# A change to a kernel

A Trainium2 kernel in raw Bass. Each change is traced through the code before it is run; then its result is given, and at the end why.

## The kernel

This version passes the check below. Parts that the changes do not touch are left out, as marked.

~~~python
from contextlib import ExitStack
import numpy as np
import concourse.bass as bass
from concourse import mybir
F32, BF16 = mybir.dt.float32, mybir.dt.bfloat16
I32, U32, U8 = mybir.dt.int32, mybir.dt.uint32, mybir.dt.uint8
ALU = mybir.AluOpType
ACT = mybir.ActivationFunctionType
AX = mybir.AxisListType.X
B, S, D = 16, 128, 128
GB = 4
NG, GT = B // GB, GB * S
A0, E0 = 32, 16
H, DH = 16, 8
HQ = 4
NQ = H // HQ
# ... lines 17 to 23 stand in the diff
TWO_PI_PARTS = (6.28125, 0.0019340515136718750, 1.2556659146e-06)
ROUNDER = 12582912.0
SETUP_ID2 = 11
# ... lines 27 to 33 stand in the diff
    eng.wait_ge(sem, value)
def after_start(eng, sem, value):
    if not (isinstance(value, int) and value <= 0):
        eng.wait_ge(sem, value)
class Chain:
    def __init__(self, eng, sem, base=0):
        self.eng, self.sem, self.base, self.n = eng, sem, base, 0
    def did(self, ins):
        ins.then_inc(self.sem, 1)
        self.n += 1
    def join(self):
        self.eng.wait_ge(self.sem, self.base + self.n)
    def join_apart(self, met, met_value):
        wait_apart(self.eng, self.sem, self.base + self.n, met, met_value)
    def step(self, ins):
        self.did(ins)
        self.join()
# ... lines 51 to 54 left out
def build(nc, ctx, dram, out):
    def sb(name, shape, dt=F32):
        return ctx.enter_context(nc.sbuf_tensor(name, shape, dt))
    def sem(name):
        return ctx.enter_context(nc.semaphore(name))
    x_in = sb("x_in", [S, B, D])
    x2 = x_in
    l0_area = sb("l0_area", [128, 8192])
    xT = l0_area[:, 0:2048]
    hT = l0_area[0:A0, 2048:4096]
    eT = l0_area[0:A0 + 1, 4096:6144]
    x1 = l0_area[:, 6144:8192].rearrange("p (b d) -> p b d", b=B)
    w1e = l0_area[:, 0:4096].rearrange("p (e f) -> p e f", e=E3)
    w2e = l0_area[:, 4096:8192].rearrange("p (e c d) -> p e c d", e=E3, c=FC)
    xn1 = sb("xn1", [S, B, D])
# ... lines 70 to 73 left out
    biasx = sb("biasx", [S, GB, H, S])
    stack_area = sb("stack_area", [128, 2 * 2 * H * GT], BF16)
    qst = stack_area[:, 0:2 * H * GT].rearrange("p (r h t) -> p r h t", r=2, h=H)
    kst = stack_area[:, 2 * H * GT:].rearrange("p (r h t) -> p r h t", r=2, h=H)
# ... lines 78 to 83 left out
    combT = ff_area[0:E3, 12800:13312]
    xs_slot = ff_area[:, 13312:13824].rearrange("p (b d) -> p b d", b=GB)
# ... lines 86 to 100 stand in the diff
    wsel = sb("wsel", [A0, B, A0])
    yT = [sb(f"yT{p}", [D, GB, S]) for p in range(2)]
# ... lines 103 to 109 stand in the diff
    mres = sb("mres", [S, H])
# ... lines 111 to 113 left out
    ctxn = sb("ctxn", [S, D])
    ctx2T = sb("ctx2T", [D, S])
# ... lines 116 to 130 stand in the diff
    domb = sb("domb", [A0, B])
# ... lines 132 to 146 stand in the diff
    top = sb("top", [S, GB, 8])
    topi = sb("topi", [S, GB, 8], U32)
    topf = sb("topf", [S, GB, 8])
    gate = sb("gate", [S, 4, GB])
# ... lines 151 to 157 stand in the diff
        return ps[:, n, :].rearrange("p (a b) -> p a b", a=4)
# ... lines 159 to 171 stand in the diff
    setup_pe = sem("setup_pe")
    setup_a = sem("setup_a")
    xT_psum, xT_ready = sem("xT_psum"), sem("xT_ready")
    down_psum, gelu_ready = sem("down_psum"), sem("gelu_ready")
    exp_psum, eT_ready = sem("exp_psum"), sem("eT_ready")
    up_psum, up_read = sem("up_psum"), sem("up_read")
# ... lines 178 to 187 stand in the diff
    pv_done, ctxs_ready, ctxn_psum, ctxn_ready = (sem("pv_done"), sem("ctxs_ready"), sem("ctxn_psum"),
                                                  sem("ctxn_ready"))
    ctx2_psum, ctx2_ready, wo_psum, x2_ready = sem("ctx2_psum"), sem("ctx2_ready"), sem("wo_psum"), sem("x2_ready")
    l_act, den_v = sem("l_act"), sem("den_v")
# ... lines 192 to 202 left out
    e_logit, e_top, e_gate, e_comb, e_combT, e_cT, e_b2, e_acc = (
        sem(n) for n in ("e_logit", "e_top", "e_gate", "e_comb", "e_combT", "e_cT", "e_b2", "e_acc"))
# ... lines 205 to 242 stand in the diff
            for which, st_, pcs in ((0, qst, Q_PIECES), (1, kst, K_PIECES)):
                for c, p in enumerate(pcs):
                    sp.dma_start(st_[DH * c:DH * c + DH, par, :, :],
                                 scr[which, p, :, bass.ts(g, GT)].rearrange("(h r) t -> r h t", r=DH)
                                 ).then_inc(stack_in, 16)
        for g in range(NG):
            for which in range(2):
                store_pieces(g, which)
            if g == 0:
                sp.wait_ge(memsets, 2)
                sp.wait_ge(pieces_out[0], 16)
                sp.wait_ge(pieces_out[1], 16)
                load_stack(0, 0)
        sp.wait_ge(pieces_out[0], 16 * NG)
        sp.wait_ge(pieces_out[1], 16 * NG)
        def load_group(g):
            if not (isinstance(g, int) and g == 1):
                sp.wait_ge(scores_ready, (g - 1) * GB * NQ)
            sp.wait_ge(stack_in, g * 12 * 16)
            load_stack(g, g % 2)
            for j in range(GB):
                sp.wait_ge(xt_ready, ((g - 1) * GB + j + 1) * NQ)
# ... lines 265 to 282 left out
        def refill(g):
            for j in range(GB):
                wait_apart(sp, wo2_psum, (g - 1) * GB + j + 1, setup_v, SETUP_ID2)
                load_l2(g * GB + j, j)
            wait_apart(sp, x4_ready, g, setup_v, SETUP_ID2)
# ... lines 288 to 290 left out
        def store(g):
            sp.wait_ge(m_acc, (g + 1) * E3 * GB)
            sp.dma_start(out_rows[:, bass.ts(g, GB), :], x4[:, bass.ts(g, GB), :]).then_inc(stored, 16)
# ... lines 294 to 299 left out
        sp.wait_ge(stored, 16 * NG)
    @block.tensor
# ... lines 302 to 339 stand in the diff
            for j in range(GB):
# ... lines 341 to 355 stand in the diff
            for j in range(GB):
# ... lines 357 to 362 stand in the diff
                pe.wait_ge(yT_ready, g - 1)
# ... lines 364 to 368 left out
            for which, w in ((0, w_q), (1, w_k)):
                if g >= 1:
                    pe.wait_ge(qkf_ready, 2 * g - 1 + which)
                mm(ps[:, 2 + which, :], w[:, :], y).then_inc(qk_psum, 1)
            if g == 0:
                pe.wait_ge(up_read, NG)
            if g >= 2:
                pe.wait_ge(vy_read, g - 1)
            for j in range(GB):
                bank = 4 + 2 * (g % 2) + j // 2
# ... lines 379 to 398 stand in the diff
            for i in range(HQ):
                pe.matmul(bank4(2 + q % 2)[:, i, :], biasx[:, j, q * HQ + i, :], ident[:, :], start=(i == 0),
# ... lines 401 to 405 left out
        def values(t, j, q):
            pe.wait_ge(exp_ready, NQ * t + q + 1)
            if q == 0:
                pe.wait_ge(vaug_ready, t + 1)
# ... lines 410 to 430 left out
        def attend(t, g, j, first, last):
# ... lines 432 to 454 left out
            values(t, j, 1)
# ... lines 456 to 462 stand in the diff
        for q in range(NQ):
# ... lines 464 to 475 left out
        pe.wait_ge(exp_ready, NQ * B)
# ... lines 477 to 613 left out
    @block.scalar
# ... lines 615 to 643 stand in the diff
            act.wait_ge(yT_psum, g + 1)
            if g >= 2:
                act.wait_ge(vy_psum, g - 1)
            for j in range(GB):
                b = g * GB + j
                ins = affine(yT[g % 2][:, j, :], bank4(g % 2)[:, j, :], ada[:, 0, b:b + 1], ada[:, 1, b:b + 1])
            ins.then_inc(yT_ready, 1)
# ... lines 651 to 657 stand in the diff
            if not (isinstance(t, int) and t == 0):
                act.wait_ge(ctxn_psum, t)
            act.activation(ctxs[:, :, :], bank4(4), ACT.Copy).then_inc(ctxs_ready, 1)
        def context_turned(t):
# ... lines 662 to 664 left out
            act.activation(ctx2T[:, :], ps[:, 7, 0:128], ACT.Copy).then_inc(ctx2_ready, 1)
        def exponent(t, q):
            act.wait_ge(xt_ready, NQ * t + q + 1)
            if not (isinstance(t, int) and 4 * t + q < 2):
                act.wait_ge(pv_done, NQ * t + q - 1)
            act.activation(pT[q % 2], bank4(2 + q % 2), ACT.Exp).then_inc(exp_ready, 1)
        def attend(t, first):
# ... lines 672 to 674 left out
            if not first:
                act.wait_ge(xt_ready, NQ * t)
            act.activation(mT[:, :], ps[:, 5, 0:64].bitcast(BF16), ACT.Copy).then_inc(mT_ready, 1)
# ... lines 678 to 698 left out
        def ff_hidden(n, chunks):
            for c in chunks:
                act.wait_ge(w1_psum, FC * n + c + 1)
                act.activation(ff1T[:, c, :], ps[:, 4 + c % 2, :], ACT.Gelu_apprx_sigmoid,
                               bias=col(C_B1 + c)).then_inc(ff_ready, 1)
# ... lines 704 to 706 left out
        def l2_hidden(n, j):
# ... lines 708 to 710 left out
            for c in range(FC):
                ins = act.activation(h2T[j % 2][:, c, :], bank4(4 + j % 2)[:, c, :], ACT.Gelu,
                                     bias=bi2[:, c, bass.ds(n * GB + j, 1)])
# ... lines 714 to 723 left out
        def hidden(m, e):
            after_start(act, m_w2, m * E3 + e - 1)
            for c in range(FC):
                act.wait_ge(m_w1, FC * (m * E3 + e) + c + 1)
                act.activation(ffT[e % 2][:, c, :], ps[:, c % 2, :], ACT.Relu,
                               bias=b1e[:, e * FC + c:e * FC + c + 1]).then_inc(m_hid, 1)
# ... lines 730 to 761 left out
    def rsqrt(ch, v, var, eps, n):
# ... lines 763 to 766 left out
        for _ in range(3):
            ch.step(v.tensor_tensor(a, y, y, ALU.mult))
            ch.step(v.scalar_tensor_tensor(out=a, in0=a, scalar=-0.5, in1=ve, op0=ALU.mult, op1=ALU.mult))
            ch.step(v.scalar_tensor_tensor(out=y, in0=a, scalar=1.5, in1=y, op0=ALU.add, op1=ALU.mult))
# ... lines 771 to 777 stand in the diff
        rsqrt(ch, v, mv[:, 0:n, 1], eps, n)
    def apply_norm(v, o, i, j):
        return v.tensor_scalar(o, i, mv[:, j, 0:1], rs[:, 3, j:j + 1], ALU.subtract, ALU.mult)
# ... lines 781 to 787 stand in the diff
        ch.did(v.tensor_scalar(idf[:, 7, :], id0, -float(E0), None, ALU.add))
        ch.did(v.tensor_scalar(tmp[:, 0, :], tim, 40.0, FREQ, ALU.mult, ALU.mult))
# ... lines 790 to 812 left out
        v.wait_ge(setup_pe, 1)
        ch.did(v.tensor_copy(wsel[:, :, :], ps[0:A0, 4, :].rearrange("p (o b) -> p b o", o=A0)))
# ... lines 815 to 886 stand in the diff
                                                 -3.0e38, ALU.add, ALU.max, mx[:, j % 2, h:h + 1])
# ... lines 888 to 890 left out
            v.wait_ge(scores_read, NQ * (t + 1))
# ... lines 892 to 894 left out
            v.tensor_scalar(mp[:, 0:16], m, -1.0, None, ALU.mult).then_inc(att_v, 1)
            v.wait_ge(att_v, n + 1)
            v.scalar_tensor_tensor(out=mres[:, :], in0=m, scalar=-1.0, in1=mp[:, 0:16], op0=ALU.mult,
                                   op1=ALU.subtract).then_inc(att_v, 1)
# ... lines 899 to 901 left out
            v.tensor_tensor(mp[:, 32:48], mres[:, :], mp[:, 16:32], ALU.subtract).then_inc(mp_ready, 1)
# ... lines 903 to 929 left out
        for first, count in ((0, GB), (GB, B - GB)):
# ... lines 931 to 939 left out
        fc.step(v.scalar_tensor_tensor(out=sty[:, 0, :], in0=sty[:, 2, :], scalar=0.0, in1=sty[:, 3, :],
                                       op0=ALU.max, op1=ALU.add))
# ... lines 942 to 946 left out
        def norm4(sc, n):
# ... lines 948 to 958 left out
            v.tensor_tensor(x4[:, bass.ts(n, GB), :], r3, rows2[:, :, 2, :], ALU.add).then_inc(x4_ready, 1)
# ... lines 960 to 969 left out
        def token_norm(sc, n):
            v.wait_ge(e_hl, n + 1)
            norm_stats(sc, v, lambda j: hl[:, j, :], 1e-8)
            sl = bass.ts(n, GB)
# ... lines 974 to 976 left out
            for j in range(GB):
                ins = v.tensor_scalar(hfs[:, j, :], hl[:, j, :], rs[:, 3, j:j + 1], rs[:, 2, j:j + 1], ALU.mult, ALU.add)
                if j < GB - 1:
# ... lines 980 to 989 stand in the diff
            sc.did(v.tensor_copy(topf[:, :, :], topi[:, :, :]))
            v.tensor_tensor(gate[:, 0, :], top[:, :, 1], top[:, :, 0], ALU.subtract).then_inc(e_top, 1)
# ... lines 992 to 1001 left out
            v.tensor_tensor(combs[:, :, :], combs[:, :, :], comb2[:, :, :], ALU.add).then_inc(e_comb, 1)
            v.wait_ge(e_comb, n + 1)
            sc.step(v.tensor_copy(comb[:, bass.ts(n, GB), :], combs[:, :, :]))
        def add_bias(n):
            v.wait_ge(e_b2, n + 1)
            v.tensor_tensor(x4[:, bass.ts(n, GB), :], bank4(7), x4[:, bass.ts(n, GB), :], ALU.add).then_inc(e_acc, 1)
            v.wait_ge(e_acc, n + 1)
        def add_expert(m, e):
            v.wait_ge(m_w2, m * E3 + e + 1)
# ... lines 1011 to 1042 left out
        sc = Chain(v, side_v)
# ... lines 1044 to 1052 left out
    @block.gpsimd
    def _(pool):
# ... lines 1055 to 1109 stand in the diff
            pool.wait_ge(xs_ready, 1 if isinstance(n, int) and n == 0 else 2)
            pool.tensor_tensor(x2[:, bass.ts(n, GB), :], x2[:, bass.ts(n, GB), :],
                               rows[:, 4:5, :].to_broadcast([S, GB, D]), ALU.add).then_inc(x2b_ready, 1)
            pool.wait_ge(x2b_ready, n + 1)
        def keep_columns(n):
            pool.wait_ge(e_hfs, n + 1)
            pool.tensor_copy(hcols[:, bass.ts(n, GT)].rearrange("p (b s) -> p b s", b=GB), hfs).then_inc(e_hcols, 1)
# ... lines 1117 to 1121 left out
        with pool.Fori(2, NG) as n:
            pool.wait_ge(xs_psum, n)
            pool.tensor_copy(xs_slot, xs1[:, bass.ts(n, GB), :]).then_inc(xs_staged, 1)
# ... lines 1125 to 1131 stand in the diff
    from concourse.bass_utils import run_bass_kernel_spmd
    def arr(name):
        return np.asarray(inputs[name])
    def column(v):
        n = v.shape[0]
        if n > 128:
            return v.reshape(-1, 128).T
# ... lines 1139 to 1144 stand in the diff
    cc = np.zeros((128, 32), np.float32)
    cc[:, 0] = np.arange(128)
    cc[:, 1] = np.concatenate([freq, freq])
    cc[half:, 2] = np.float32(np.pi / 2)
# ... lines 1149 to 1184 stand in the diff
        a = np.ascontiguousarray(a)
# ... lines 1186 to 1190 left out
~~~

## The check

Each version is built for the chip and then run in the instruction-level simulator with its race detector on. The run must end, and the outputs must be finite and agree with the reference within bounds. A version can fail by a data race, a semaphore race, a deadlock, NaN or inf, wrong values, a read of memory that it has not written, or a refusal by the build. The simulator fills memory that was never written with NaN and refuses most reads of bytes that still belong to an earlier tile.

## Change 1, to the kernel above

~~~diff
--- before.py
+++ after.py
@@ -17,7 +17,9 @@
 FF, FC = 512, 4
 E2, E3 = 8, 8
 SUB, SE = 32, 64
+N_CONST, N_EARLY, N_WEIGHT = 200, 1632, 1832
 CW = 32
+C_VECTORS = 14
 MASKED = -1.0e30
 Q_PIECES = (0, 0, 1, 1, 0, 2)
 K_PIECES = (0, 1, 0, 1, 2, 0)
@@ -27,7 +29,7 @@
 SETUP_ONEHOT = 14
 SETUP_ANGLE = 22
 SETUP_WSEL = 24
-SETUP_ADA = 29
+SETUP_ADA = 28
 def wait_apart(eng, sem, value, met, met_value):
     value = value if isinstance(value, int) else eng.to_reg(value)
     eng.wait_ge(met, met_value)
@@ -86,15 +88,9 @@
     w2slot = [biasx[:, j, 0:8, :].rearrange("p a b -> p (a b)") for j in range(GB)]
     rows2 = biasx[:, :, 8:11, :]
     early = y_rows[:, :, :].rearrange("p b d -> p (b d)")
-    bi_sb = early[0:E2, 0:512]
-    w_h1 = early[0:SE, 512:640]
-    w_h2 = early[:, 640:768]
-    w_s1 = early[:, 768:832]
-    w_s2 = early[0:64, 832:1088]
-    sel_small = early[0:SUB, 1088:1216]
-    w_down = early[:, 1216:1248]
-    w_up = early[0:A0 + 1, 1248:1376]
-    w_ada = early[:, 1376:1632]
+    w_down, w_up, sel_small = early[:, 0:32], early[0:A0 + 1, 32:160], early[0:SUB, 160:288]
+    bi_sb, w_h1, w_h2 = early[0:E2, 288:800], early[0:SE, 800:928], early[:, 928:1056]
+    w_s1, w_s2, w_ada = early[:, 1056:1120], early[0:64, 1120:1376], early[:, 1376:1632]
     p_area = sb("p_area", [128, 1024])
     pT = [p_area[:, 512 * p:512 * p + 512].rearrange("p (h q) -> p h q", h=HQ) for p in range(2)]
     ew0 = p_area[0:E0 + 1, :]
@@ -103,7 +99,7 @@
     qkf = [sb(f"qkf{p}", [D, GT]) for p in range(2)]
     pieces = [sb(f"pieces{p}", [D, 3, GT], BF16) for p in range(2)]
     vaug = [sb(f"vaug{p}", [S, H, CW]) for p in range(2)]
-    mneg = [sb(f"mneg{p}", [S, S], BF16) for p in range(2)]
+    mneg = sb("mneg", [S, S])
     mask = sb("mask", [S, B, S], U8)
     msel = sb("msel", [128, H], BF16)
     mx = sb("mx", [S, 2, H])
@@ -116,15 +112,14 @@
     den = sb("den", [S, H])
     rden = sb("rden", [S, H])
     nanfix = sb("nanfix", [S, B])
-    ident = sb("ident", [128, 128])
+    packed = sb("packed", [128, N_CONST])
+    ident, cst, iota8 = packed[:, 0:128], packed[:, 128:160], packed[:, 160:168]
+    cols = packed[:, 168:200]
     identb = sb("identb", [128, 128], BF16)
-    maskedb = sb("maskedb", [128, 128], BF16)
-    cst = sb("cst", [128, 32])
     ids = sb("ids", [128, 4, B], I32)
     idf = sb("idf", [128, 8, B])
     oh = sb("oh", [128, 5, B])
     id2 = sb("id2", [1, B], I32)
-    cols = sb("cols", [128, 64])
     rows = sb("rows", [128, 5, D])
     tmp = sb("tmp", [128, 8, B])
     ada = sb("ada", [D, 2, B])
@@ -132,15 +127,10 @@
     bi2 = sb("bi2", [128, FC, B])
     sty = sb("sty", [D, 4, B])
     hyp = sb("hyp", [128, 4, B])
-    w_q = sb("w_q", [D, D])
-    w_k = sb("w_k", [D, D])
-    w_vi = sb("w_vi", [D, 2 * D])
-    w_o = sb("w_o", [D, D])
-    w_1 = sb("w_1", [D, FF])
-    w_2 = sb("w_2", [128, FC, D])
-    w_r = sb("w_r", [D, E3])
-    be2 = sb("be2", [E3, D])
-    b1e = sb("b1e", [128, E3 * FC])
+    weights = sb("weights", [128, N_WEIGHT])
+    w_q, w_k, w_vi, w_o = weights[:, 0:128], weights[:, 128:256], weights[:, 256:512], weights[:, 512:640]
+    w_1, w_2 = weights[:, 640:1152], weights[:, 1152:1664].rearrange("p (c d) -> p c d", c=FC)
+    w_r, be2, b1e = weights[:, 1664:1672], weights[0:E3, 1672:1800], weights[:, 1800:1832]
     st = sb("st", [128, B, 6])
     mv = sb("mv", [128, B, 2])
     rs = sb("rs", [128, 4, B])
@@ -151,7 +141,6 @@
     comb = sb("comb", [S, B, E3])
     comb2 = sb("comb2", [S, GB, E3])
     combs = sb("combs", [S, GB, E3])
-    iota8 = sb("iota8", [128, 8])
     ps = ctx.enter_context(nc.psum_tensor("ps", [128, 8, 512], F32))
     scr = nc.dram_tensor("qk_pieces", [2, 3, 128, B * S], BF16).ap()
     def bank4(n):
@@ -159,13 +148,13 @@
     IOTA, FREQ, PHASE, TURN = (cst[:, i:i + 1] for i in range(4))
     hsel = cst[:, 8:24]
     (C_DOWN, C_ADA0, C_ADA1, C_BQ, C_BK, C_G2, C_BETA2, C_LNG, C_LNB, C_HB1, C_HB2, C_SB1, C_SG, C_SB,
-     C_B1) = range(15)
+     C_B1) = range(C_VECTORS + 1)
     def flat(x):
         return x.rearrange("p b d -> p (b d)")
     def col(i, n=128):
         return cols[0:n, i:i + 1]
     x_loaded = [sem(f"x_loaded{g}") for g in range(NG)]
-    small_loaded = sem("small_loaded")
+    first_loaded, early_loaded, weights_loaded = sem("first_loaded"), sem("early_loaded"), sem("weights_loaded")
     bias_loaded = [sem(f"bias_loaded{j}") for j in range(GB)]
     memsets = sem("memsets")
     setup_v = sem("setup_v")
@@ -178,10 +167,10 @@
     xa_ready, x1_ready, pool_own = sem("xa_ready"), sem("x1_ready"), sem("pool_own")
     xn1_ready, yT_psum, yT_ready = sem("xn1_ready"), sem("yT_psum"), sem("yT_ready")
     qk_psum, qkf_ready, vy_psum, vy_read = sem("qk_psum"), sem("qkf_ready"), sem("vy_psum"), sem("vy_read")
-    piece1, rest1, piece2, piece3 = sem("piece1"), sem("rest1"), sem("piece2"), sem("piece3")
+    pieces_v, pieces_p, piece3 = sem("pieces_v"), sem("pieces_p"), [sem("piece3_q"), sem("piece3_k")]
     pieces_out = [sem(f"pieces_out{p}") for p in range(2)]
     stack_in = sem("stack_in")
-    vaug_ready, mneg_ready = sem("vaug_ready"), sem("mneg_ready")
+    vaug_ready, mneg_ready, bias_masked = sem("vaug_ready"), sem("mneg_ready"), sem("bias_masked")
     scores_ready, scores_read = sem("scores_ready"), sem("scores_read")
     mp_ready, mT_psum, mT_ready = sem("mp_ready"), sem("mT_psum"), sem("mT_ready")
     xt_ready, exp_ready = sem("xt_ready"), sem("exp_ready")
@@ -205,38 +194,29 @@
     m_w1, m_hid, m_w2, m_acc = (sem(n) for n in ("m_w1", "m_hid", "m_w2", "m_acc"))
     stored = sem("stored")
     block = ctx.enter_context(nc.Block())
-    small = [
-        (ident[:, :], dram["c_ident"]), (cst[:, :], dram["c_cols"]), (iota8[:, :], dram["c_iota8"].partition_broadcast(128)),
-        (ids[:, 0, :], dram["itok_B_0_15"].partition_broadcast(128)),
-        (ids[:, 1, :], dram["itok_B_34_63"].partition_broadcast(128)),
-        (ids[:, 2, :], dram["itok_B_0_7"].partition_broadcast(128)),
-        (ids[:, 3, :], dram["itok_B_6_14"].partition_broadcast(128)),
-        (ew0[0:E0, :], dram["expert_W"]), (ew0[E0:E0 + 1, :], dram["c_eye_row"]),
-        (sel_small[0:E0, 64:96], dram["expert_b"]), (sel_small[0:E0, 96:128], dram["domain_emb"]),
-        (w_down[:, :], dram["down_WT"]), (w_up[:, :], dram["up_WTb"]),
-        (cols[:, 0:C_B1 + FC], dram["cols"]), (w_ada[:, :], dram["W_ada"]),
-        (rows[:, :, :], dram["rows"].partition_broadcast(128)),
-        (w_q[:, :], dram["Wq"]), (w_k[:, :], dram["Wk"]), (w_vi[:, 0:D], dram["Wv"]), (w_vi[:, D:2 * D], dram["c_ident"]),
-        (w_o[:, :], dram["Wo"]), (w_1[:, :], dram["W1"]), (w_2[:, :, :], dram["W2"]),
-        (sel_small[0:SUB, 0:64], dram["subj_emb"]), (bi_sb[:, :], dram["bi"]),
-        (w_h1[:, :], dram["hyp_w1"]), (w_h2[:, :], dram["hyp_w2"]), (w_s1[:, :], dram["sty_w1"]),
-        (w_s2[:, :], dram["sty_w2"]), (w_r[:, :], dram["router_w"]), (be2[:, :], dram["exp_b2"]),
-        (b1e[:, :], dram["exp_b1T"]), (mask[:, :, :], dram["mask"]),
-    ]
-    N_SMALL = 16 * len(small)
+    FIRST, EARLY, WEIGHTS = 16 * 4, 16, 16 * 3
     @block.sync
     def _(sp):
         x_dram = dram["x"].rearrange("b s d -> s b d")
         def load_bias(b, j):
             sp.dma_start(biasx[:, j, :, :], dram["attn_bias"][b]).then_inc(bias_loaded[j], 16)
-        for g in range(NG):
+        def load_x(g):
             sp.dma_start(x_in[:, g * GB:(g + 1) * GB, :], x_dram[:, g * GB:(g + 1) * GB, :]).then_inc(x_loaded[g], 16)
-        for dst, src in small:
-            sp.dma_start(dst, src).then_inc(small_loaded, 16)
+        sp.dma_start(ids[:, :, :], dram["ids"].partition_broadcast(128)).then_inc(first_loaded, 16)
+        sp.dma_start(packed[:, :], dram["consts"]).then_inc(first_loaded, 16)
+        load_x(0)
+        sp.dma_start(early[:, 0:288], dram["early"][:, 0:288]).then_inc(first_loaded, 16)
+        sp.dma_start(ew0, dram["adapters"]).then_inc(first_loaded, 16)
+        for g in range(1, NG):
+            load_x(g)
+        sp.dma_start(early[:, 288:N_EARLY], dram["early"][:, 288:N_EARLY]).then_inc(early_loaded, 16)
+        sp.dma_start(rows[:, :, :], dram["rows"].partition_broadcast(128)).then_inc(weights_loaded, 16)
+        sp.dma_start(weights[:, :], dram["weights"]).then_inc(weights_loaded, 16)
+        sp.dma_start(mask[:, :, :], dram["mask"]).then_inc(weights_loaded, 16)
         for j in range(GB):
             load_bias(j, j)
         def store_pieces(g, which):
-            sp.wait_ge(piece3, 2 * g + which + 1)
+            sp.wait_ge(piece3[which], g + 1)
             sp.dma_start(scr[which, :, :, g * GT:(g + 1) * GT].rearrange("p d t -> d p t"),
                          pieces[which][:, :, :]).then_inc(pieces_out[which], 16)
         def load_stack(g, par):
@@ -302,38 +282,30 @@
     def _(pe):
         def mm(o, l, r, start=True, stop=True, **kw):
             return pe.matmul(o, l, r, start=start, stop=stop, **kw)
-        pe.wait_ge(small_loaded, N_SMALL)
+        def turn_x(g):
+            pe.wait_ge(x_loaded[g], 16)
+            if g >= 2:
+                pe.wait_ge(xT_ready, g - 1)
+            for j in range(GB):
+                ins = pe.transpose(bank4(g % 2)[:, j, :], x_in[:, g * GB + j, :], ident[:, :])
+            ins.then_inc(xT_psum, 1)
+        pe.wait_ge(first_loaded, FIRST)
+        turn_x(0)
+        turn_x(1)
         pe.wait_ge(setup_v, SETUP_ONEHOT)
         for o in range(A0):
             ins = mm(ps[0:A0, 4, o * B:(o + 1) * B], ew0[:, o * A0:(o + 1) * A0], oh[0:E0 + 1, 0, :])
         ins.then_inc(setup_pe, 1)
         mm(ps[0:A0, 5, 0:B], sel_small[0:E0, 64:96], oh[0:E0, 0, :], stop=False)
         mm(ps[0:A0, 5, 0:B], sel_small[0:E0, 96:128], oh[0:E0, 1, :], start=False).then_inc(setup_pe, 1)
-        for c in range(FC):
-            ins = mm(ps[:, 6, 32 + c * B:32 + (c + 1) * B], bi_sb[:, c * 128:(c + 1) * 128], oh[0:E2, 2, :])
-        mm(ps[0:SE, 7, 0:B], sel_small[0:SUB, 0:64], oh[0:SUB, 3, :]).then_inc(setup_pe, 1)
-        pe.wait_ge(setup_a, 1)
-        for i in range(2):
-            ins = mm(ps[:, 6, i * B:(i + 1) * B], w_ada[:, i * D:(i + 1) * D], tmp[:, 7, :])
-        ins.then_inc(setup_pe, 1)
-        for g in range(NG):
-            pe.wait_ge(x_loaded[g], 16)
-            if g >= 2:
-                pe.wait_ge(xT_ready, g - 1)
-            for j in range(GB):
-                ins = pe.transpose(bank4(g % 2)[:, j, :], x_in[:, g * GB + j, :], ident[:, :])
-            ins.then_inc(xT_psum, 1)
-        pe.wait_ge(setup_a, 2)
-        mm(ps[:, 7, 16:32], w_h1[:, :], hyp[0:SE, 0, :]).then_inc(setup_pe, 1)
+        turn_x(2)
+        turn_x(3)
         for g in range(NG):
             pe.wait_ge(xT_ready, g + 1)
             if g >= 2:
                 pe.wait_ge(gelu_ready, g - 1)
             mm(ps[0:A0, 2 + g % 2, :], w_down[:, :], xT[:, g * GT:(g + 1) * GT]).then_inc(down_psum, 1)
-        pe.wait_ge(setup_a, 3)
-        mm(ps[:, 7, 32:48], w_h2[:, :], hyp[:, 1, :]).then_inc(setup_pe, 1)
-        pe.wait_ge(setup_v, SETUP_WSEL)
-        for g in range(NG):
+        def adapt(g):
             pe.wait_ge(gelu_ready, g + 1)
             if g >= 2:
                 pe.wait_ge(eT_ready, g - 1)
@@ -341,15 +313,7 @@
                 b = g * GB + j
                 ins = mm(ps[0:A0, 4 + g % 2, j * S:(j + 1) * S], wsel[:, b, :], hT[:, b * S:(b + 1) * S])
             ins.then_inc(exp_psum, 1)
-        pe.wait_ge(setup_a, 4)
-        mm(ps[0:64, 7, 48:64], w_s1[:, :], hyp[:, 2, :]).then_inc(setup_pe, 1)
-        pe.wait_ge(setup_a, 5)
-        mm(ps[:, 7, 64:80], w_s2[:, 0:128], hyp[0:64, 3, :])
-        mm(ps[:, 7, 80:96], w_s2[:, 128:256], hyp[0:64, 3, :]).then_inc(setup_pe, 1)
-        pe.wait_ge(setup_a, 6)
-        pe.wait_ge(memsets, 1)
-        pe.wait_ge(setup_v, SETUP_ADA)
-        for g in range(NG):
+        def up(g):
             pe.wait_ge(eT_ready, g + 1)
             if g >= 2:
                 pe.wait_ge(up_read, g - 1)
@@ -357,6 +321,36 @@
                 b = g * GB + j
                 ins = mm(bank4(6 + g % 2)[:, j, :], eT[:, b * S:(b + 1) * S], w_up[:, :])
             ins.then_inc(up_psum, 1)
+        pe.wait_ge(memsets, 1)
+        pe.wait_ge(setup_v, SETUP_WSEL)
+        adapt(0)
+        adapt(1)
+        up(0)
+        adapt(2)
+        up(1)
+        pe.wait_ge(early_loaded, EARLY)
+        for c in range(FC):
+            mm(ps[:, 1, 32 + c * B:32 + (c + 1) * B], bi_sb[:, c * 128:(c + 1) * 128], oh[0:E2, 2, :])
+        mm(ps[0:SE, 1, 96:112], sel_small[0:SUB, 0:64], oh[0:SUB, 3, :]).then_inc(setup_pe, 1)
+        pe.wait_ge(setup_a, 1)
+        for i in range(2):
+            ins = mm(ps[:, 1, i * B:(i + 1) * B], w_ada[:, i * D:(i + 1) * D], tmp[:, 7, :])
+        ins.then_inc(setup_pe, 1)
+        adapt(3)
+        pe.wait_ge(setup_a, 2)
+        mm(ps[:, 1, 112:128], w_h1[:, :], hyp[0:SE, 0, :]).then_inc(setup_pe, 1)
+        up(2)
+        pe.wait_ge(setup_a, 3)
+        mm(ps[:, 1, 128:144], w_h2[:, :], hyp[:, 1, :]).then_inc(setup_pe, 1)
+        up(3)
+        pe.wait_ge(setup_a, 4)
+        mm(ps[0:64, 1, 144:160], w_s1[:, :], hyp[:, 2, :]).then_inc(setup_pe, 1)
+        pe.wait_ge(setup_a, 5)
+        mm(ps[:, 1, 160:176], w_s2[:, 0:128], hyp[0:64, 3, :])
+        mm(ps[:, 1, 176:192], w_s2[:, 128:256], hyp[0:64, 3, :]).then_inc(setup_pe, 1)
+        pe.wait_ge(setup_a, 6)
+        pe.wait_ge(setup_v, SETUP_ADA)
+        pe.wait_ge(weights_loaded, WEIGHTS)
         for g in range(NG):
             pe.wait_ge(xn1_ready, g + 1)
             if g >= 2:
@@ -379,20 +373,16 @@
                 ins = mm(ps[:, bank, (j % 2) * 256:(j % 2) * 256 + 256], yT[g % 2][:, j, :], w_vi[:, :])
             ins.then_inc(vy_psum, 1)
         def scores(tn, gn, jn, q):
-            if q == 0:
-                pe.wait_ge(mneg_ready, tn + 1)
-                if jn == 0:
-                    pe.wait_ge(stack_in, (gn + 1) * 12 * 16)
+            if q == 0 and jn == 0:
+                pe.wait_ge(stack_in, (gn + 1) * 12 * 16)
             if not (isinstance(tn, int) and 4 * tn + q < 2):
                 pe.wait_ge(scores_read, NQ * tn + q - 1)
             par = gn % 2
             for i in range(HQ):
                 h = q * HQ + i
-                mm(bank4(q % 2)[:, i, :], qst[:, par, h, jn * S:(jn + 1) * S],
-                         kst[:, par, h, jn * S:(jn + 1) * S], start=(i == 0), stop=False,
-                         skip_group_check=True)
-            mm(bank4(q % 2), maskedb[:, :], mneg[jn % 2][:, :].unsqueeze(1).to_broadcast([128, HQ, S]),
-               start=False, skip_group_check=True).then_inc(scores_ready, 1)
+                ins = mm(bank4(q % 2)[:, i, :], qst[:, par, h, jn * S:(jn + 1) * S],
+                         kst[:, par, h, jn * S:(jn + 1) * S])
+            ins.then_inc(scores_ready, 1)
         def turn(t, j, q):
             if not (isinstance(t, int) and 4 * t + q < 2):
                 pe.wait_ge(exp_ready, NQ * t + q - 1)
@@ -456,7 +446,7 @@
             turn(t, j, 3)
             values(t, j, 2)
             values(t, j, 3)
-        pe.wait_ge(memsets, 5)
+        pe.wait_ge(memsets, 4)
         pe.wait_ge(yT_ready, NG)
         pe.wait_ge(qkf_ready, 2 * NG)
         pe.wait_ge(vy_read, NG)
@@ -615,29 +605,29 @@
     def _(act):
         def affine(o, i, scale, bias):
             return act.activation(o, i, ACT.Identity, scale=scale, bias=bias)
+        act.preload_act_table(ACT.Gelu)
+        for g in range(NG):
+            act.wait_ge(xT_psum, g + 1)
+            act.activation(xT[:, g * GT:(g + 1) * GT], ps[:, g % 2, :], ACT.Copy).then_inc(xT_ready, 1)
+        for g in range(NG):
+            act.wait_ge(down_psum, g + 1)
+            act.activation(hT[:, g * GT:(g + 1) * GT], ps[0:A0, 2 + g % 2, :], ACT.Gelu,
+                           bias=col(C_DOWN, A0)).then_inc(gelu_ready, 1)
         act.wait_ge(setup_v, SETUP_ANGLE)
         act.activation(tmp[:, 6, :], tmp[:, 5, :], ACT.Sin).then_inc(l_act, 1)
         act.wait_ge(l_act, 1)
         act.activation(tmp[:, 7, :], tmp[:, 6, :], ACT.Silu).then_inc(setup_a, 1)
-        act.preload_act_table(ACT.Gelu)
         act.wait_ge(setup_pe, 3)
-        act.activation(hyp[0:SE, 0, :], ps[0:SE, 7, 0:B], ACT.Copy).then_inc(setup_a, 1)
-        for g in range(NG):
-            act.wait_ge(xT_psum, g + 1)
-            act.activation(xT[:, g * GT:(g + 1) * GT], ps[:, g % 2, :], ACT.Copy).then_inc(xT_ready, 1)
+        act.activation(hyp[0:SE, 0, :], ps[0:SE, 1, 96:112], ACT.Copy).then_inc(setup_a, 1)
         act.wait_ge(setup_pe, 5)
-        act.activation(hyp[:, 1, :], ps[:, 7, 16:32], ACT.Relu, bias=col(C_HB1)).then_inc(setup_a, 1)
-        for g in range(NG):
-            act.wait_ge(down_psum, g + 1)
-            act.activation(hT[:, g * GT:(g + 1) * GT], ps[0:A0, 2 + g % 2, :], ACT.Gelu,
-                           bias=col(C_DOWN, A0)).then_inc(gelu_ready, 1)
+        act.activation(hyp[:, 1, :], ps[:, 1, 112:128], ACT.Relu, bias=col(C_HB1)).then_inc(setup_a, 1)
         act.wait_ge(setup_pe, 6)
-        affine(hyp[:, 2, :], ps[:, 7, 32:48], 1.0, col(C_HB2)).then_inc(setup_a, 1)
+        affine(hyp[:, 2, :], ps[:, 1, 128:144], 1.0, col(C_HB2)).then_inc(setup_a, 1)
         act.wait_ge(setup_pe, 7)
-        act.activation(hyp[0:64, 3, :], ps[0:64, 7, 48:64], ACT.Relu, bias=col(C_SB1, 64)).then_inc(setup_a, 1)
+        act.activation(hyp[0:64, 3, :], ps[0:64, 1, 144:160], ACT.Relu, bias=col(C_SB1, 64)).then_inc(setup_a, 1)
         act.wait_ge(setup_pe, 8)
-        affine(sty[:, 2, :], ps[:, 7, 64:80], 1.0, col(C_SG)).then_inc(l_act, 1)
-        affine(sty[:, 1, :], ps[:, 7, 80:96], 1.0, col(C_SB)).then_inc(setup_a, 1)
+        affine(sty[:, 2, :], ps[:, 1, 160:176], 1.0, col(C_SG)).then_inc(l_act, 1)
+        affine(sty[:, 1, :], ps[:, 1, 176:192], 1.0, col(C_SB)).then_inc(setup_a, 1)
         act.wait_ge(setup_v, SETUP_ADA)
         act.preload_act_table(ACT.Exp)
         for g in range(NG):
@@ -651,7 +641,9 @@
             for which, cb, sc in ((0, C_BQ, DH ** -0.5), (1, C_BK, 1.0)):
                 act.wait_ge(qk_psum, 2 * g + which + 1)
                 if g >= 1:
-                    act.wait_ge(piece3, 2 * g - 1 + which)
+                    act.wait_ge(piece3[which], g)
+                    act.wait_ge(pieces_out[which], 16 * g)
+                affine(pieces[which][:, 0, :], ps[:, 2 + which, :], sc, col(cb))
                 affine(qkf[which][:, :], ps[:, 2 + which, :], sc, col(cb)).then_inc(qkf_ready, 1)
         def context_out(t):
             act.wait_ge(pv_done, NQ * (t + 1))
@@ -771,7 +763,7 @@
     def norm_stats(ch, v, src, eps, n=GB):
         for j in range(n):
             ch.did(v.bn_stats(st[:, j, :], src(j)))
-        ch.join_apart(small_loaded, N_SMALL)
+        ch.join_apart(first_loaded, FIRST)
         for j in range(n):
             ch.did(v.bn_aggr(mv[:, j, :], st[:, j, :]))
         ch.join()
@@ -781,7 +773,7 @@
     @block.vector
     def _(v):
         ch = Chain(v, setup_v)
-        v.wait_ge(small_loaded, N_SMALL)
+        v.wait_ge(first_loaded, FIRST)
         ch.step(v.tensor_copy(idf[:, 0:4, :], ids[:, :, :]))
         id0, tim, i2, i3 = (idf[:, i, :] for i in range(4))
         ch.did(v.tensor_scalar(idf[:, 4, :], id0, 0.0, float(E0 - 1), ALU.max, ALU.min))
@@ -815,72 +807,81 @@
         v.wait_ge(setup_pe, 2)
         ch.did(v.tensor_copy(domb[:, :], ps[0:A0, 5, 0:B]))
         assert ch.n == SETUP_WSEL, ch.n
-        v.wait_ge(setup_pe, 4)
-        ch.did(v.tensor_copy(bi2[:, :, :], ps[:, 6, 32:32 + FC * B].rearrange("p (c b) -> p c b", c=FC)))
-        ch.did(v.tensor_scalar(ada[:, 0, :], ps[:, 6, 0:B], col(C_ADA0), 1.0, ALU.add, ALU.add))
-        ch.did(v.tensor_scalar(ada[:, 1, :], ps[:, 6, B:2 * B], col(C_ADA1), None, ALU.add))
-        ch.did(v.tensor_reduce(nanfix[:, :], mask[:, :, :], AX, ALU.min))
-        ch.did(v.tensor_scalar(col(C_BQ), col(C_BQ), DH ** -0.5, None, ALU.mult))
-        ch.join()
-        assert ch.n == SETUP_ADA, ch.n
-        ch.step(v.tensor_scalar(nanfix[:, :], nanfix[:, :], 3.0e38, 3.0e38, ALU.mult, ALU.mult))
-        ch.step(v.tensor_scalar(nanfix[:, :], nanfix[:, :], 0.0, None, ALU.mult))
+        def adaptive():
+            v.wait_ge(setup_pe, 4)
+            ch.did(v.tensor_copy(bi2[:, :, :], ps[:, 1, 32:32 + FC * B].rearrange("p (c b) -> p c b", c=FC)))
+            ch.did(v.tensor_scalar(ada[:, 0, :], ps[:, 1, 0:B], col(C_ADA0), 1.0, ALU.add, ALU.add))
+            ch.did(v.tensor_scalar(ada[:, 1, :], ps[:, 1, B:2 * B], col(C_ADA1), None, ALU.add))
+            ch.did(v.tensor_scalar(col(C_BQ), col(C_BQ), DH ** -0.5, None, ALU.mult))
+            assert ch.n == SETUP_ADA, ch.n
+        def all_masked():
+            v.wait_ge(weights_loaded, WEIGHTS)
+            ch.step(v.tensor_reduce(nanfix[:, :], mask[:, :, :], AX, ALU.min))
+            ch.step(v.tensor_scalar(nanfix[:, :], nanfix[:, :], 3.0e38, 3.0e38, ALU.mult, ALU.mult))
+            ch.step(v.tensor_scalar(nanfix[:, :], nanfix[:, :], 0.0, None, ALU.mult))
         lc = Chain(v, l0_v)
-        for g in range(NG):
+        def domain_bias(g):
             v.wait_ge(exp_psum, g + 1)
             v.tensor_tensor(eT[0:A0, g * GT:(g + 1) * GT].rearrange("p (b s) -> p b s", b=GB),
                             ps[0:A0, 4 + g % 2, :].rearrange("p (b s) -> p b s", b=GB),
                             domb[:, g * GB:(g + 1) * GB].unsqueeze(2).to_broadcast([A0, GB, S]),
                             ALU.add).then_inc(eT_ready, 1)
-        def l0_first(g):
+        def norms(g):
+            first = list(range(g * GB, (g + 1) * GB)) if g < NG else []
+            second = list(range((g - 1) * GB, g * GB)) if g else []
+            if first:
+                v.wait_ge(up_psum, g + 1)
+                v.tensor_tensor(x1[:, first[0]:first[0] + GB, :], bank4(6 + g % 2), x_in[:, first[0]:first[0] + GB, :],
+                                ALU.add).then_inc(up_read, 1)
+                v.wait_ge(up_read, g + 1)
+            if second:
+                v.wait_ge(x1_ready, g)
+            both = first + second
+            norm_stats(lc, v, lambda j: x1[:, both[j], :], 1e-5, len(both))
+            for j, b in enumerate(both):
+                ins = apply_norm(v, xn1[:, b, :], x1[:, b, :], j)
+                if j == len(first) - 1:
+                    ins.then_inc(xa_ready, 1)
+                elif j == len(both) - 1:
+                    ins.then_inc(xn1_ready, 1)
+                else:
+                    lc.did(ins)
+        def project_in(g):
             sl = slice(g * GB, (g + 1) * GB)
-            v.wait_ge(up_psum, g + 1)
-            v.tensor_tensor(x1[:, sl, :], bank4(6 + g % 2), x_in[:, sl, :], ALU.add).then_inc(up_read, 1)
-            v.wait_ge(up_read, g + 1)
-            norm_stats(lc, v, lambda j: x1[:, g * GB + j, :], 1e-5)
-            for j in range(GB):
-                ins = apply_norm(v, xn1[:, g * GB + j, :], x1[:, g * GB + j, :], j)
-            ins.then_inc(xa_ready, 1)
-            v.wait_ge(xa_ready, g + 1)
-        def l0_second(g):
-            v.wait_ge(x1_ready, g + 1)
-            norm_stats(lc, v, lambda j: x1[:, g * GB + j, :], 1e-5)
-            for j in range(GB):
-                ins = apply_norm(v, xn1[:, g * GB + j, :], x1[:, g * GB + j, :], j)
-                if j < GB - 1:
-                    lc.did(ins)
-            ins.then_inc(xn1_ready, 1)
-        def project_in(g):
-            for which in range(2):
-                v.wait_ge(qkf_ready, 2 * g + which + 1)
-                if g:
-                    v.wait_ge(pieces_out[which], 16 * g)
-                v.tensor_copy(pieces[which][:, 0, :], qkf[which][:, :]).then_inc(piece1, 1)
-                v.wait_ge(rest1, 2 * g + which + 1)
-                v.tensor_copy(pieces[which][:, 1, :], qkf[which][:, :]).then_inc(piece2, 1)
-            sl = slice(g * GB, (g + 1) * GB)
+            v.wait_ge(qkf_ready, 2 * g + 1)
+            whole, p = qkf[0][:, :], pieces[0]
+            pc.step(v.tensor_tensor(whole, whole, p[:, 0, :], ALU.subtract))
+            pc.step(v.tensor_copy(p[:, 1, :], whole))
+            v.tensor_tensor(p[:, 2, :], whole, p[:, 1, :], ALU.subtract).then_inc(piece3[0], 1)
             v.wait_ge(vy_psum, g + 1)
             b0 = 4 + 2 * (g % 2)
             vy = ps[:, b0:b0 + 2, :].rearrange("p n (j c) -> p (n j) c", j=2)
             lc.did(v.tensor_tensor(v_rows[:, sl, :], vy[:, :, 0:D], rows[:, 2:3, :].to_broadcast([S, GB, D]), ALU.add))
             v.tensor_tensor(y_rows[:, sl, :], vy[:, :, D:2 * D], rows[:, 3:4, :].to_broadcast([S, GB, D]),
                             ALU.add).then_inc(vy_read, 1)
-        for g in range(NG):
-            l0_first(g)
-            if g:
-                l0_second(g - 1)
+        pc = Chain(v, pieces_v)
+        domain_bias(0)
+        domain_bias(1)
+        norms(0)
+        domain_bias(2)
+        adaptive()
+        domain_bias(3)
+        norms(1)
+        norms(2)
         project_in(0)
-        l0_second(NG - 1)
-        for g in range(1, NG):
-            project_in(g)
-        v.wait_ge(memsets, 6)
+        norms(3)
+        project_in(1)
+        norms(4)
+        project_in(2)
+        all_masked()
+        project_in(3)
+        v.wait_ge(memsets, 5)
         NATT = 3
         def attend(t, j, first):
             for q in range(NQ):
                 if q == 0:
-                    g1 = (t - j + GB)
-                    v.wait_ge(bias_loaded[j], 4 * g1)
-                wait_apart(v, scores_ready, NQ * t + q + 1, small_loaded, N_SMALL)
+                    v.wait_ge(bias_masked, t + 1)
+                wait_apart(v, scores_ready, NQ * t + q + 1, first_loaded, FIRST)
                 for i in range(HQ):
                     h = q * HQ + i
                     ins = v.tensor_tensor_reduce(biasx[:, j, h, :], bank4(q % 2)[:, i, :], biasx[:, j, h, :], 1.0,
@@ -980,10 +981,10 @@
                     sc.did(ins)
             ins.then_inc(e_hfs, 1)
         def pick(sc, n):
-            wait_apart(v, e_logit, n + 1, small_loaded, N_SMALL)
+            wait_apart(v, e_logit, n + 1, first_loaded, FIRST)
             for j in range(GB):
                 sc.did(v.max(top[:, j, :], ps[:, 7, j * E3:(j + 1) * E3]))
-            sc.join_apart(small_loaded, N_SMALL)
+            sc.join_apart(first_loaded, FIRST)
             for j in range(GB):
                 sc.did(v.max_index(topi[:, j, :], top[:, j, :], ps[:, 7, j * E3:(j + 1) * E3]))
             sc.join()
@@ -1055,55 +1056,58 @@
         ms = Chain(pool, memsets)
         ms.step(pool.memset(l0_area[32:33, 4096:6144], 1.0))
         ms.step(pool.memset(stack_area[:, :].bitcast(U32), 0))
-        pool.wait_ge(small_loaded, N_SMALL)
+        pool.wait_ge(first_loaded, FIRST)
         ms.step(pool.tensor_copy(identb[:, :], ident[:, :]))
-        ms.step(pool.tensor_scalar(maskedb[:, :], ident[:, :], MASKED, None, ALU.mult))
         ms.step(pool.tensor_copy(msel[:, :], hsel))
         ms.step(pool.memset(mp[:, :], 0.0))
         for p in range(2):
             ms.step(pool.memset(vaug[p][:, :, :], 0.0))
             ms.step(pool.memset(vaug[p][:, :, DH:DH + 1], 1.0))
-        po = Chain(pool, pool_own)
-        for g in range(2 * NG):
-            if g < NG:
-                pool.wait_ge(xa_ready, g + 1)
-                sl = slice(g * GB, (g + 1) * GB)
-                po.step(pool.tensor_tensor(x1[:, sl, :], xn1[:, sl, :], rows[:, 0:1, :].to_broadcast([S, GB, D]), ALU.mult))
-                pool.tensor_tensor(x1[:, sl, :], x1[:, sl, :], rows[:, 1:2, :].to_broadcast([S, GB, D]),
-                                   ALU.add).then_inc(x1_ready, 1)
-                pool.wait_ge(x1_ready, g + 1)
-            else:
-                for which in range(2):
-                    k = 2 * (g - NG) + which
-                    pool.wait_ge(piece1, k + 1)
-                    pool.tensor_tensor(qkf[which][:, :], qkf[which][:, :], pieces[which][:, 0, :],
-                                       ALU.subtract).then_inc(rest1, 1)
-                    pool.wait_ge(rest1, k + 1)
-                    pool.wait_ge(piece2, k + 1)
-                    pool.tensor_tensor(pieces[which][:, 2, :], qkf[which][:, :], pieces[which][:, 1, :],
-                                       ALU.subtract).then_inc(piece3, 1)
-                    pool.wait_ge(piece3, k + 1)
-        pool.wait_ge(memsets, 10)
+        pool.wait_ge(weights_loaded, WEIGHTS)
+        po, pk = Chain(pool, pool_own), Chain(pool, pieces_p)
+        def scale_x1(g):
+            pool.wait_ge(xa_ready, g + 1)
+            sl = slice(g * GB, (g + 1) * GB)
+            po.step(pool.tensor_tensor(x1[:, sl, :], xn1[:, sl, :], rows[:, 0:1, :].to_broadcast([S, GB, D]), ALU.mult))
+            pool.tensor_tensor(x1[:, sl, :], x1[:, sl, :], rows[:, 1:2, :].to_broadcast([S, GB, D]),
+                               ALU.add).then_inc(x1_ready, 1)
+            pool.wait_ge(x1_ready, g + 1)
+        def key_pieces(g):
+            pool.wait_ge(qkf_ready, 2 * g + 2)
+            whole, p = qkf[1][:, :], pieces[1]
+            pk.step(pool.tensor_tensor(whole, whole, p[:, 0, :], ALU.subtract))
+            pk.step(pool.tensor_copy(p[:, 1, :], whole))
+            pool.tensor_tensor(p[:, 2, :], whole, p[:, 1, :], ALU.subtract).then_inc(piece3[1], 1)
+            pool.wait_ge(piece3[1], g + 1)
+        scale_x1(0)
+        scale_x1(1)
+        scale_x1(2)
+        key_pieces(0)
+        scale_x1(3)
+        for g in range(1, NG):
+            key_pieces(g)
         pool.wait_ge(vy_read, NG)
-        def mask_score(t, j, early):
-            if not early:
-                pool.wait_ge(scores_ready, NQ * (t - 1))
-            pool.tensor_copy(mneg[j % 2][:, :], mask[:, bass.ds(t, 1), :].rearrange("p a k -> p (a k)")
-                             ).then_inc(mneg_ready, 1)
+        def mask_bias(t, j):
+            pool.tensor_scalar(mneg[:, :], mask[:, bass.ds(t, 1), :].rearrange("p a k -> p (a k)"), MASKED, None,
+                               ALU.mult).then_inc(mneg_ready, 1)
             pool.wait_ge(mneg_ready, t + 1)
+            pool.wait_ge(bias_loaded[j], 4 * (t - j + GB))
+            pool.tensor_tensor(biasx[:, j, :, :], biasx[:, j, :, :], mneg[:, :].unsqueeze(1).to_broadcast([S, H, S]),
+                               ALU.add).then_inc(bias_masked, 1)
+            pool.wait_ge(bias_masked, t + 1)
         def values(t, j, early):
             if not early:
                 pool.wait_ge(pv_done, NQ * (t - 1))
             pool.tensor_copy(vaug[j % 2][:, :, 0:DH],
                              v_rows[:, bass.ds(t, 1), :].rearrange("p a (h r) -> p (a h) r", h=H)).then_inc(vaug_ready, 1)
             pool.wait_ge(vaug_ready, t + 1)
-        mask_score(0, 0, True)
+        mask_bias(0, 0)
         for j in range(1, GB):
-            mask_score(j, j, j < 2)
+            mask_bias(j, j)
             values(j - 1, j - 1, j < 3)
         with pool.Fori(1, NG) as g:
             for j in range(GB):
-                mask_score(g * GB + j, j, False)
+                mask_bias(g * GB + j, j)
                 values(g * GB + j - 1, (j - 1) % GB, False)
         values(B - 1, B - 1, False)
         def residual_bias(n):
@@ -1125,7 +1129,6 @@
             pool.wait_ge(xs_staged, n - 1)
             residual_bias(n)
             keep_columns(n)
-CONSTS = ["c_ident", "c_cols", "c_iota8", "c_eye_row"]
 OUT_SHAPE = (B, S, D)
 def kernel(**inputs):
     import concourse.bacc as bacc
@@ -1139,6 +1142,9 @@
         c = np.zeros((128, 1), v.dtype)
         c[:n, 0] = v
         return c
+    def beside(*arrays):
+        return np.concatenate([np.concatenate([a, np.zeros((128 - a.shape[0], a.shape[1]), a.dtype)], 0)
+                               for a in arrays], 1)
     l0, l1, l2, l3 = "L0_cond_", "L1_cond_", "L2_cond_", "L3_cond_"
     half = D // 2
     freq = np.exp(np.arange(half, dtype=np.float32) * np.float32(-np.log(10000.0) / (half - 1))).astype(np.float32)
@@ -1149,36 +1155,35 @@
     cc[half:, 3] = 0.25
     for p in range(3):
         cc[p * H:(p + 1) * H, 8:8 + H] = np.eye(H)
+    vectors = beside(*[column(c) for c in (
+        arr(l0 + "down_b"), arr(l1 + "b_ada")[:D], arr(l1 + "b_ada")[D:], arr(l1 + "bq"), arr(l1 + "bk"),
+        arr(l1 + "g2"), arr(l1 + "beta2"), arr(l3 + "ln_g"), arr(l3 + "ln_b"), arr(l3 + "hyp_b1"),
+        arr(l3 + "hyp_b2"), arr(l3 + "sty_b1"), arr(l3 + "sty_b2")[:D], arr(l3 + "sty_b2")[D:], arr(l1 + "b1"))],
+        np.zeros((128, 32 - (C_VECTORS + FC)), np.float32))
     data = {
         "x": arr("x"),
         "attn_bias": arr("fside_Bx16xSxS_0").transpose(0, 2, 1, 3),
         "mask": np.ascontiguousarray(arr("mask_Bx1xSxS_bk0")[:, 0].transpose(1, 0, 2)),
-        "expert_W": arr(l0 + "expert_W").reshape(E0, A0 * A0),
-        "expert_b": arr(l0 + "expert_b"), "domain_emb": arr(l0 + "domain_emb"),
-        "down_WT": arr(l0 + "down_W").T,
-        "up_WTb": np.concatenate([arr(l0 + "up_W").T, arr(l0 + "up_b")[None]], 0),
-        "W_ada": arr(l1 + "W_ada"), "Wq": arr(l1 + "Wq"), "Wk": arr(l1 + "Wk"), "Wv": arr(l1 + "Wv"),
-        "Wo": arr(l1 + "Wo"), "W1": arr(l1 + "W1"),
-        "W2": arr(l1 + "W2").reshape(FC, 128, D).transpose(1, 0, 2),
-        "subj_emb": arr(l3 + "subj_emb"), "bi": arr(l2 + "bi"),
-        "hyp_w1": arr(l3 + "hyp_w1"), "hyp_w2": arr(l3 + "hyp_w2"), "sty_w1": arr(l3 + "sty_w1"),
-        "sty_w2": arr(l3 + "sty_w2"), "router_w": arr(l3 + "router_w"), "exp_b2": arr(l3 + "exp_b2"),
-        "exp_b1T": arr(l3 + "exp_b1").reshape(E3 * FC, 128).T,
+        "ids": np.stack([arr("itok_B_0_15"), arr("itok_B_34_63"), arr("itok_B_0_7"), arr("itok_B_6_14")], 0),
+        "consts": beside(np.eye(128, dtype=np.float32), cc, np.tile(np.arange(8, dtype=np.float32), (128, 1)), vectors),
+        "adapters": np.concatenate([arr(l0 + "expert_W").reshape(E0, A0 * A0),
+                                    np.eye(A0, dtype=np.float32).reshape(1, -1)], 0),
+        "early": beside(
+            arr(l0 + "down_W").T, np.concatenate([arr(l0 + "up_W").T, arr(l0 + "up_b")[None]], 0),
+            beside(arr(l3 + "subj_emb"), arr(l0 + "expert_b"), arr(l0 + "domain_emb")),
+            arr(l2 + "bi"), arr(l3 + "hyp_w1"), arr(l3 + "hyp_w2"), arr(l3 + "sty_w1"), arr(l3 + "sty_w2"),
+            arr(l1 + "W_ada")),
+        "weights": beside(
+            arr(l1 + "Wq"), arr(l1 + "Wk"), arr(l1 + "Wv"), np.eye(128, dtype=np.float32), arr(l1 + "Wo"),
+            arr(l1 + "W1"), arr(l1 + "W2").reshape(FC, 128, D).transpose(1, 0, 2).reshape(128, FC * D),
+            arr(l3 + "router_w"), arr(l3 + "exp_b2"), arr(l3 + "exp_b1").reshape(E3 * FC, 128).T),
         "exp_w1": arr(l3 + "exp_w1"),
         "exp_w2": arr(l3 + "exp_w2").reshape(E3, FC, 128, D).transpose(2, 0, 1, 3),
         "l2_w": np.concatenate([arr(l2 + "Wi"), arr(l2 + "Wo").reshape(E2, FC, 128, D).transpose(0, 2, 1, 3)
                                 .reshape(E2, 128, FC * D)], 2),
         "l2_rows": np.stack([arr(l2 + "bo"), arr(l2 + "gamma"), arr(l2 + "beta")], 1),
         "rows": np.stack([arr(l0 + "ln_gamma"), arr(l0 + "ln_beta"), arr(l1 + "bv"), arr(l1 + "bo"), arr(l1 + "b2")], 0),
-        "cols": np.concatenate([column(c) for c in (
-            arr(l0 + "down_b"), arr(l1 + "b_ada")[:D], arr(l1 + "b_ada")[D:], arr(l1 + "bq"), arr(l1 + "bk"),
-            arr(l1 + "g2"), arr(l1 + "beta2"), arr(l3 + "ln_g"), arr(l3 + "ln_b"), arr(l3 + "hyp_b1"),
-            arr(l3 + "hyp_b2"), arr(l3 + "sty_b1"), arr(l3 + "sty_b2")[:D], arr(l3 + "sty_b2")[D:], arr(l1 + "b1"))], 1),
-        "c_ident": np.eye(128, dtype=np.float32), "c_cols": cc,
-        "c_iota8": np.arange(8, dtype=np.float32), "c_eye_row": np.eye(A0, dtype=np.float32).reshape(1, -1),
     }
-    for name in ("itok_B_0_15", "itok_B_34_63", "itok_B_0_7", "itok_B_6_14"):
-        data[name] = arr(name)
     nc = bacc.Bacc("TRN2", target_bir_lowering=False, num_devices=1)
     arrays, aps = {}, {}
     for name, a in data.items():
~~~

### Trace

1. The diff in order.
- Constants: `N_CONST`, `N_EARLY`, `N_WEIGHT`, `C_VECTORS`; `SETUP_ADA` 29 to 28.
- Buffers: the `early` views over `y_rows` are repacked; `mneg` is one fp32 tile; `maskedb` goes; `packed` and `weights` hold the former small tiles.
- Semaphores: `small_loaded` becomes `first_loaded`, `early_loaded`, `weights_loaded`; `piece1/rest1/piece2` become `pieces_v/pieces_p`; `piece3` is split per operand; `bias_masked` is new.
- SP: the loads are merged; `store_pieces` waits on `piece3[which]`.
- PE: `adapt` and `up` are interleaved with setup matmuls in bank 1 (formerly 6 and 7); `scores` loses its mask matmul; the memsets wait is 4.
- ACT: the setup order moves; it now writes `pieces[which][:, 0, :]`.
- DVE: `adaptive`, `all_masked`, `norms`, `project_in` in a new order.
- Pool: `scale_x1`, `key_pieces`, `mask_bias`.
- Host: packed arrays.

2. Packing. `early` is 32 + 128 + 128 + 512 + 128 + 128 + 64 + 256 + 256 = 1632. `weights` is 128 + 128 + 256 + 128 + 512 + 512 + 8 + 128 + 32 = 1832. `packed` is 128 + 32 + 8 + 32 = 200, and `vectors` has 14 + 4 + 14 = 32 columns. Host order matches view order, and `beside` pads rows to 128. Closed.

3. Load counts. `first_loaded` gets ids, packed, early[0:288] and adapters: 4 × 16 = 64 = `FIRST`. `early_loaded` gets 16. `weights_loaded` gets rows, weights and mask: 48. All waits are for full totals, so the Trainium skill's warning ("DMA: Bandwidth & Descriptors") about partial counts is not triggered. Does ACT read `col(C_DOWN)` without a load wait? Its `down_psum` wait follows PE's `first_loaded` wait. Pool waits for `weights_loaded` before reading `rows`. Closed.

4. `SETUP_ADA`. `SETUP_WSEL` is 24; `adaptive` adds bi2, two ada ops and BQ, giving 28. The mask reduction moved to `all_masked`. The assertion holds.

5. Memsets. Pool steps are 1 (ones row), 2 (stack), 3 identb, 4 msel, 5 mp, then four vaug steps, 9 in all. PE's 4 covers msel and DVE's 5 covers mp. Vaug is written by Pool before its own `values`. Closed.

6. Bank 1 setup. PE finishes the subject matmul in `ps[0:SE, 1, 96:112]` (`setup_pe` 3), then needs only `setup_a` 1, the Silu, before `mm(ps[:, 1, i * B:(i + 1) * B], w_ada...)`. ACT, after that same Silu and `setup_pe` 3, reads `ps[0:SE, 1, 96:112]`. Are those ordered? No: columns differ, bank and quadrants are the same. Later `adaptive` on DVE reads bank 1 after `setup_pe` 4, while PE writes columns 112:128 after `setup_a` 2. Formerly banks 6 and 7 kept them apart. The Trainium skill's "PSUM — Partial Sum Buffer" page says such same-bank accesses of two engines collide when simultaneous. This is a possible fault, dependent on timing. It stays open.

7. PE, ACT and DVE in the early part. PE: `turn_x(0)`, `turn_x(1)`, setup_pe 1 and 2, `turn_x(2)` with `xT_ready` 1, `turn_x(3)` with 2. ACT makes all four copies first, needing only `xT_psum`. Down g=2 needs `gelu_ready` 1, which follows the four copies. `adapt(0)`, `adapt(1)` give `exp_psum` 2; DVE's `domain_bias(0)`, `domain_bias(1)` give `eT_ready` 2. `up(0)` gives `up_psum` 1; `norms(0)` sets `up_read` 1 and `xa_ready` 1. `adapt(2)`, `domain_bias(2)`: `eT_ready` 3. `up(1)`: `up_psum` 2. `adaptive` waits for `setup_pe` 4, which PE reaches through `setup_a` 1. `adapt(3)` then `domain_bias(3)`: `eT_ready` 4. `up(2)` needs `up_read` 1; it passes.

8. `norms(1)`: `up_psum` 2 is there; it sets `up_read` 2, waits `x1_ready` 1 from `scale_x1(0)`, and sets `xa_ready` 2 and `xn1_ready` 1. `up(3)` needs `up_read` 2 and passes. `norms(2)`: `up_psum` 3, `up_read` 3, `x1_ready` 2 from `scale_x1(1)`, `xa_ready` 3, `xn1_ready` 2. PE passes setup_a 4, 5 and 6, and `SETUP_ADA`. No cycle so far.

9. Next on DVE is `project_in(0)`. It waits `qkf_ready` 1, which PE and ACT supply from `xn1_ready` 1. It then runs `v.wait_ge(vy_psum, g + 1)`, that is 1. Who increments `vy_psum`? PE, at the end of the projection loop's g = 0 trip. In that trip, after the two query/key matmuls and before the value matmuls, stands the untouched `if g == 0: pe.wait_ge(up_read, NG)`, that is 4.

10. Who brings `up_read` to 4? Only `norms(g)` when `first` is non-empty, once each for g = 0 to 3. The fourth is in `norms(3)`, which DVE issues after `project_in(0)`. At this point `up_read` is 3. PE waits for 4 before giving `vy_psum` 1; DVE waits for `vy_psum` 1 before it can reach `norms(3)`. Does another printed increment of `up_read` break this? None exists. Could PE hoist value matmuls over the wait? The wait is in PE's own program before them. The old order ran `l0_first` for all four groups before `project_in(0)`, so the same PE wait was satisfied there. The cycle is closed and holds on every schedule.

11. Remaining places. ACT's `pieces` write waits for `piece3[which]` g and `pieces_out[which]` 16g, so the store has read the old piece. `qkf` is rewritten only after `piece3[which]`. `mask_bias` adds into `biasx` after the bias load, and DVE waits `bias_masked` t + 1. `mneg` has one slot, but Pool waits for `bias_masked` before the next write. The omitted refill lines for biasx cannot be settled. Each score matmul now starts and stops on disjoint columns, so no partial sum is lost.

12. Weighing. The certain fault is the cycle PE `up_read` 4, DVE `vy_psum` 1. The bank 1 sharing in step 6 comes earlier in program order but needs overlap in time, and the bytes differ, so it ranks second. The forecast is that the run stops with PE and DVE waiting on each other in group 0 of the projection.

Verdict before the run: it deadlocks (chance of passing: 3 in 100).

### Result

The version failed with a data race.

~~~text
PsumBankConflict: PSUM bank conflict (core 0): Activation READ(ps) and the earlier PE WRITE(ps) both use PSUM bank 1, partitions 0-31, and nothing orders them: the earlier instruction is PE instruction #81 and engine Activation is only synchronized with PE instructions through #79.
Prior Instruction I-837 :  PE Matmult out=[dt.float32@ps_set+528:[[4096, 128], [1, 16]]] in=[dt.float32@tmp_set+112:[[128, 128], [1, 16]], dt.float32@y_rows_set+1504:[[2048, 128], [1, 128]]] start_tensor_calc=True stop_tensor_calc=True tile_size=(128, 128) tile_position=(0, 0)  update:S[setup_pe]++1
Current Instruction I-3965 : ACT Activation wait:S[setup_pe]>=3 out=[dt.float32@hyp_set:[[64, 64], [1, 16]]] in=[dt.float32@ps_set+608:[[4096, 64], [1, 16]], 0, 1, 0] func=ActivationFunctionType.Copy  update:S[setup_a]++1
~~~

## Trying a fix

Step 6 found it: PE #81 (I-837) writes `ps` offset 528, bank 1's second `w_ada` product; ACT I-3965 reads 608, `ps[0:SE, 1, 96:112]`, synchronized only through #79. Bank 0 takes the `bi2` and `ada` products. Steps 9 and 10's cycle is cured by waiting at g = 1.

~~~diff
--- before.py
+++ after.py
@@ -331,9 +331,9 @@
         pe.wait_ge(early_loaded, EARLY)
         for c in range(FC):
-            mm(ps[:, 1, 32 + c * B:32 + (c + 1) * B], bi_sb[:, c * 128:(c + 1) * 128], oh[0:E2, 2, :])
+            mm(ps[:, 0, 32 + c * B:32 + (c + 1) * B], bi_sb[:, c * 128:(c + 1) * 128], oh[0:E2, 2, :])
         mm(ps[0:SE, 1, 96:112], sel_small[0:SUB, 0:64], oh[0:SUB, 3, :]).then_inc(setup_pe, 1)
         pe.wait_ge(setup_a, 1)
         for i in range(2):
-            ins = mm(ps[:, 1, i * B:(i + 1) * B], w_ada[:, i * D:(i + 1) * D], tmp[:, 7, :])
+            ins = mm(ps[:, 0, i * B:(i + 1) * B], w_ada[:, i * D:(i + 1) * D], tmp[:, 7, :])
         ins.then_inc(setup_pe, 1)
         adapt(3)
@@ -365,5 +365,5 @@
                     pe.wait_ge(qkf_ready, 2 * g - 1 + which)
                 mm(ps[:, 2 + which, :], w[:, :], y).then_inc(qk_psum, 1)
-            if g == 0:
+            if g == 1:
                 pe.wait_ge(up_read, NG)
             if g >= 2:
@@ -810,7 +810,7 @@
         def adaptive():
             v.wait_ge(setup_pe, 4)
-            ch.did(v.tensor_copy(bi2[:, :, :], ps[:, 1, 32:32 + FC * B].rearrange("p (c b) -> p c b", c=FC)))
-            ch.did(v.tensor_scalar(ada[:, 0, :], ps[:, 1, 0:B], col(C_ADA0), 1.0, ALU.add, ALU.add))
-            ch.did(v.tensor_scalar(ada[:, 1, :], ps[:, 1, B:2 * B], col(C_ADA1), None, ALU.add))
+            ch.did(v.tensor_copy(bi2[:, :, :], ps[:, 0, 32:32 + FC * B].rearrange("p (c b) -> p c b", c=FC)))
+            ch.did(v.tensor_scalar(ada[:, 0, :], ps[:, 0, 0:B], col(C_ADA0), 1.0, ALU.add, ALU.add))
+            ch.did(v.tensor_scalar(ada[:, 1, :], ps[:, 0, B:2 * B], col(C_ADA1), None, ALU.add))
             ch.did(v.tensor_scalar(col(C_BQ), col(C_BQ), DH ** -0.5, None, ALU.mult))
             assert ch.n == SETUP_ADA, ch.n
~~~

Bank 0 is free after `xT_ready` 3 and is reused only after `SETUP_ADA`; in bank 1 every PE write now follows ACT's previous read through `setup_a`. Values of g = 0 use banks 4 and 5, covered by `eT_ready` 4; g = 1 first needs banks 6 and 7, so `norms(3)` can run before that wait matters. The main risk is a later conflict that rests on left-out lines. Chance of passing: 80 in 100.

The patched version passed the check.

The pass confirms that the reported pair is gone and that the patched version ends; no run tested the `up_read` edit alone, and it was not run on a chip. The patch cures the fault and gives up only the change's placing of the `bi2` and `ada` products in bank 1. "every PE write now follows ACT's previous read through `setup_a`" fails for the subject matmul, which follows through `xT_ready` 4. The forecast's only guess at left-out lines is its later-conflict risk.

## Why change 1 failed

The check requires accesses of two engines to one PSUM bank and partition quadrant to be ordered, even at different columns. Before the change, bank 6 held the `bi_sb` and `w_ada` products and bank 7 the subject chain, so `setup_a` 1 was wait enough.

A chip can be harmed: the Trainium skill's PSUM page says a TensorE write beside a ScalarE read in one bank and quadrant raises `PSUM_COLLISION`, even at disjoint columns, and can return wrong data. Both become ready once the Silu and the subject matmul are done, so overlap is likely; not run on a chip.

The trace in hindsight. Step 6 found the exact pair but called it "a possible fault, dependent on timing", which is false for this check, and step 12 misranked it: "needs overlap in time, and the bytes differ, so it ranks second". It was assumed without checking that the race detector needs overlap or shared bytes. Step 6 had already shown that neither access waits for the other, and the waits are fixed in the code, so the pair is unordered on every schedule. ACT's copy also precedes `project_in(0)`: it releases `setup_a` 2, which PE needs before the projection loop. The bank conflict is therefore met before the cycle.

The cycle of steps 9 and 10 stands in the printed code, but the failing run stopped before it and no run showed it. The patched version lacks it: with the wait at `if g == 1`, `project_in(0)` needs only the g = 0 trip, and `norms(3)` follows before `project_in(1)`.

To carry over. When results are regrouped into one PSUM bank, check that any two accesses to one quadrant of that bank by different engines are ordered, reads and writes alike, whatever the columns. Rank an unordered pair by where it stands in the program, since the checker's PSUM bank rule needs no shared bytes.
